# A change to a kernel

A Trainium2 kernel in raw Bass. Each change is traced through the code before it is run; then its result is given, and at the end why.

## The inputs

From the reference program:

~~~python
kernel_name = 'mk_conv_preact_d1_conv_nchw256_f8da57'
_drawn_inputs = setup_inputs
def setup_inputs(seed: int = 0):
    np.random.seed(seed)
    _w = jnp.asarray
    def _rec_inputs():
        import jax
        import jax.numpy as jnp
        _gk = jax.random.key(seed)
        x = 7.22e-05 + 1 * jax.random.normal(jax.random.fold_in(_gk, 1), (8, 256, 64, 64), jnp.float32)
        return x
    x = _rec_inputs()
    def _L0_conv_setup():
        import jax, jax.numpy as jnp
        import numpy as np
        H = 8
        DK = 64
        L = 64
        BN_EPS = 1e-05
        def calc_reindexing_tensor(l, Lr):
            x = jnp.arange(l)[:, None, None]
            i = jnp.arange(l)[None, :, None]
            r = jnp.arange(-(Lr - 1), Lr)[None, None, :]
            return ((i - x == r) & (jnp.abs(i - x) <= Lr)).astype(jnp.float32)
        key = jax.random.key(seed)
        ks = jax.random.split(key, 6)
        b, c, x, y = (8, 256, 64, 64)
        dim_hidden = H * DK
        return {'img': jax.random.normal(ks[0], (b, c, x, y), jnp.float32), 'w_qkv': jax.random.normal(ks[1], (dim_hidden * 3, c), jnp.float32) * 0.02, 'w_out': jax.random.normal(ks[2], (c, dim_hidden), jnp.float32) * 0.02, 'b_out': jnp.zeros((c,), jnp.float32), 'rel_rows': jax.random.normal(ks[3], (2 * L - 1, DK), jnp.float32), 'rel_columns': jax.random.normal(ks[4], (2 * L - 1, DK), jnp.float32), 'bn_gamma': jnp.ones((DK,), jnp.float32), 'bn_beta': jnp.zeros((DK,), jnp.float32)}
    _L0_conv_all = _L0_conv_setup()
    _L0_conv_in = {k: v for k, v in _L0_conv_all.items() if k in ('w_qkv', 'w_out', 'b_out', 'rel_rows', 'rel_columns', 'bn_gamma', 'bn_beta', )}
    del _L0_conv_all
    return {
        "x": x,
        "L0_conv_w_qkv": _L0_conv_in["w_qkv"],
        "L0_conv_w_out": _L0_conv_in["w_out"],
        "L0_conv_b_out": _L0_conv_in["b_out"],
        "L0_conv_rel_rows": _L0_conv_in["rel_rows"],
        "L0_conv_rel_columns": _L0_conv_in["rel_columns"],
        "L0_conv_bn_gamma": _L0_conv_in["bn_gamma"],
        "L0_conv_bn_beta": _L0_conv_in["bn_beta"],
    }
def setup_inputs(seed=0):
    import zlib
    import numpy as np
    out = dict(_drawn_inputs(seed))
    spreads = {'L0_conv_b_out': (0.0, 0.8), 'L0_conv_bn_gamma': (1.0, 0.2), 'L0_conv_bn_beta': (0.0, 0.1)}
    factors = {}
    for name, (base, spread) in spreads.items():
        noise = np.random.default_rng([zlib.crc32(name.encode()), seed]).standard_normal(out[name].shape)
        drawn = base * np.exp(spread * noise) if base else spread * noise
        out[name] = jnp.asarray(drawn.astype(out[name].dtype))
    for name, factor in factors.items():
        out[name] = (out[name] * factor).astype(out[name].dtype)
    return out
~~~

## The kernel

This version passes the check below. Parts that the changes do not touch are left out, as marked.

~~~python
from contextlib import ExitStack
import concourse.bass as bass
from concourse import mybir
F32 = mybir.dt.float32
F16 = mybir.dt.float16
ALU = mybir.AluOpType
ACT = mybir.ActivationFunctionType
AX = mybir.AxisListType
P = 128
GN_EPS = 1e-5
BN_EPS = 1e-5
TINY = 1e-30
# ... lines 13 to 16 left out
YB = 2
XB = 2
def attention_kernel(nc, x, w_qkv_t, w_out_t, b_out, rel_rows_t, rel_cols_t, gamma, beta,
                     ident_in, group_in, parity_in, out):
    NB, C, H, W = x.shape
    CC = C // P
    DK = rel_rows_t.shape[0]
    HID = w_out_t.shape[0]
    HP = HID // P
    PIX = H * W
    HALF = W // 2
    NT = NB * HP
    NREL = 2 * W - 1
    assert DK == 64 and H == 64 and W == 64 and CC == 2 and HP == 4
    x_chunks = x.rearrange("b (c p) h w -> b c p (h w)", p=P)
# ... lines 32 to 38 stand in the diff
        order = [("kv", 0, i) for i in range(KV)] if first else []
        for hp in range(HP):
# ... lines 41 to 56 left out
    def at(b, key):
        if isinstance(b, int) and b == 0:
            return first_turn.index(key)
        kind, hp, i = key
        order = final_turn if isinstance(b, int) and b == NB - 1 else loop_turn
# ... lines 62 to 64 left out
    with ExitStack() as top:
        def sb(name, shape, dt, c=top):
            return c.enter_context(nc.sbuf_tensor(name, list(shape), dt))
        def ps(name, shape, c=top):
            return c.enter_context(nc.psum_tensor(name, list(shape), F32))
        def sem(name, c=top):
            return c.enter_context(nc.semaphore(name))
# ... lines 72 to 82 left out
        def load_y(sp, b, hp, pieces=range(8)):
            y_f = x_f[:, hp % 2, :].rearrange("p (e x) -> p e x", x=H)
            for k in pieces:
                h, e = k % 2, slice(k // 2 * 16, k // 2 * 16 + 16)
                sp.dma_start(y_f[h * 64:h * 64 + 64, e, :], y_dram[b * HP + hp].rearrange("g y h e x -> h (g y) e x")[h][:, e, :]
                             ).then_inc(y_in[hp % 2], 16)
# ... lines 89 to 95 left out
        p1 = ExitStack()
# ... lines 97 to 103 left out
        with ExitStack() as st, nc.Block() as block:
# ... lines 105 to 146 left out
            def _(dve):
# ... lines 148 to 173 left out
                for k, (src, hi, lo) in enumerate(((w_f[:, :, :], w_hi[:, :, :], w_lo[:, :, :]),
                                                   (rr_f[:, :], rr_hi[:, :], rr_lo[:, :]))):
                    dve.wait_ge(s_hi, k + 1)
                    dve.scalar_tensor_tensor(lo, src, inv_all[:, k:k + 1], hi,
                                             ALU.mult, ALU.subtract).then_inc(s_sc, 1)
                dve.wait_ge(s_hi, 3)
                dve.scalar_tensor_tensor(rc_rest[0:64, 0:NREL], rel_in[0:64, 1, :], inv_all[0:64, 2:3],
                                         rc_both[0:64, 0:NREL], ALU.mult, ALU.subtract).then_inc(s_sc, 1)
                dve.wait_ge(s_sc, 10)
            @block.scalar
            def _(act):
                act.wait_ge(s_sc, 2)
                for k, (src, hi) in enumerate(((w_f[:, :, :], w_hi[:, :, :]), (rr_f[:, :], rr_hi[:, :]),
                                               (rel_in[:, 1, :], rc_both[:, 0:NREL]))):
                    act.activation(hi, src, ACT.Copy, scale=inv_all[:, k:k + 1]).then_inc(s_hi, 1)
        with p1, nc.Block() as block:
            x_hi = sb("x_hi", [P, CC, 2, H, HALF], F16, p1)
            x_lo = sb("x_lo", [P, CC, 2, H, HALF], F16, p1)
            k_f = sb("k_f", [P, 2, HALF, P], F32, p1)
            p_hi = sb("p_hi", [P, HALF, P], F16, p1)
            p_lo = sb("p_lo", [P, HALF, P], F16, p1)
            VW = P + 2
            v_hi = sb("v_hi", [P, 2, HALF, VW], F16, p1)
            v_lo = sb("v_lo", [P, 2, HALF, VW], F16, p1)
            q_hi = sb("q_hi", [P, 2, H // XB, HALF, XB], F16, p1)
            q_lo = sb("q_lo", [P, 2, H // XB, HALF, XB], F16, p1)
            sx_hi = sb("sx_hi", [P, 2 * HALF, H], F16, p1)
            sx_lo = sb("sx_lo", [P, 2 * HALF, H], F16, p1)
            yst = sb("yst", [P, YST, 8, H], F32, p1)
# ... lines 203 to 206 left out
            diag = k_max[:, 1, :]
            negmax = sb("negmax", [P, P], F32, p1)
# ... lines 209 to 214 stand in the diff
            gs = sb("gs", [P, CC, 2], F32, p1)
            rstd = sb("rstd", [P, CC], F32, p1)
            nbias = sb("nbias", [P, CC], F32, p1)
            filled = sem("filled", p1)
# ... lines 219 to 237 left out
            ctx_out = sem("ctx_out", p1)
            ctx_st = sem("ctx_st", p1)
# ... lines 240 to 267 left out
            def x_piece(c, j):
                return x_f[:, c, j * XC:j * XC + XC].rearrange("p (x g y) -> p g x y", g=2, y=HALF)
            def turns(eng, turn):
                turn(0, first_turn)
                for b in range(1, NB - 1):
                    turn(b, loop_turn)
                turn(NB - 1, final_turn)
# ... lines 275 to 277 left out
            def _(sp):
                def load_x(index, c, quarter):
                    s = slice(quarter * XC, quarter * XC + XC)
                    sp.dma_start(x_f[:, c, s], x_chunks[index, c][:, s]).then_inc(x_in[c], 16)
                sp.sem_inc(q_st, 128)
                sp.sem_inc(ctx_st, 16)
                for s in range(YST):
                    sp.sem_inc(y_st[s], 16)
                def store_y(b, hp, i):
                    sp.wait_ge(freed, evacuated(b, ("yh", hp, i)))
                    k, g = i // 2, i % 2
# ... lines 289 to 296 stand in the diff
                        load_x(b + 1, 0, 0)
                    else:
                        sp.wait_ge(x_lo_done, NB * (CC * NXC))
                        for k in range(YST):
                            sp.wait_ge(y_st[k], 16 * (1 + 2 * YH // YST))
                        load_y(sp, 0, 0)
                        load_y(sp, 0, 1)
                    for hp in range(HP):
                        before = order is not first_turn or hp > 0
                        def store_q(h2):
                            sp.wait_ge(freed, evacuated(b, ("q", hp, Q - 1 if hp == HP - 1 else 4 * h2 + 3)))
                            for part, src in enumerate((q_hi, q_lo)):
                                for g in range(2):
                                    sp.dma_start(q_dram[b * HP + hp].rearrange("l d h g n -> l g h d n")[part, g, h2],
# ... lines 311 to 316 left out
                        def next_x(quarter):
                            if order is not final_turn and hp < CC and (hp, quarter) != (0, 0):
# ... lines 319 to 339 left out
                sp.wait_ge(q_st, 128 * (NT + 1))
                sp.wait_ge(ctx_st, 16 * (NT + 1))
                for s in range(YST):
                    sp.wait_ge(y_st[s], 16 * (NT * YH // YST + 1))
                for c in range(CC):
                    sp.wait_ge(x_in[c], 64 * NB)
            @block.tensor
            def _(pe):
                def pairs(outs, lhs, rhs, first, last, **kw):
                    for n, (a, m) in enumerate(TERMS):
                        mm = pe.matmul(outs, lhs[a], rhs[m], start=first and n == 0,
                                       stop=last and n == 2, **kw)
                    return mm
# ... lines 353 to 358 left out
                def context_piece(b, hp, piece):
                    t = b * HP + hp
# ... lines 361 to 367 stand in the diff
                                           (v_hi, v_lo)[m][:, hp % 2, y2, :],
                                           start=(y2 == 0 and k == 0), stop=(y2 == HALF - 1 and k == 2))
                    if piece == 7:
                        mm.then_inc(ctx_done, 1)
                def turn(b, order):
                    for n, (kind, hp, i) in enumerate(order):
# ... lines 374 to 376 left out
                        if kind == "kv":
# ... lines 378 to 380 left out
                            for j in range(2):
                                y2, c0 = 2 * i + j, (hp % HP) * P
                                for c in range(CC):
                                    mm = pairs(bank[:, r, j * 256:j * 256 + 256],
# ... lines 385 to 387 left out
                        elif kind == "q":
                            x0, h2 = q_item(hp, i)
                            for c in range(CC):
                                for k, (a, m) in enumerate(TERMS):
                                    for g in range(2):
                                        ww = (w_hi, w_lo)[a][:, c, hp * P + h2 * 64:hp * P + h2 * 64 + 64]
                                        mm = pe.matmul(bank[g * 64:g * 64 + 64, r, :], ww,
                                                       (x_hi, x_lo)[m][:, c, g, x0:x0 + 16, :],
                                                       start=(c == 0 and k == 0), stop=(c == CC - 1 and k == 2))
                        elif kind == "sx":
                            if i % 2 == 0:
                                pe.wait_ge(freed, evacuated(b, ("q", hp, i + 1 if hp == HP - 1 else 4 + i // 2)))
                            for j in range(8):
                                xx = 8 * i + j
                                for k, (a, m) in enumerate(TERMS):
                                    for g in range(2):
                                        mm = pe.matmul(bank[g * 64:g * 64 + 64, r, j * 64:j * 64 + 64],
# ... lines 405 to 407 left out
                        elif i % 2 == 0:
# ... lines 409 to 413 left out
                            for j in range(8):
                                y2 = 4 * i + j
                                for k, (a, m) in enumerate(TERMS):
                                    for g in range(2):
                                        half = slice(g * 64, g * 64 + 64)
                                        for h2 in range(2):
                                            own = slice(h2 * 64, h2 * 64 + 64)
                                            mm = pe.matmul(bank[own, banks[g], j * 64:j * 64 + 64],
# ... lines 422 to 424 left out
                                        if j == 7 and k == 2 and g == 0:
                                            mm.then_inc(filled, 1)
                        if kind != "yh" or i % 2 == 0:
                            mm.then_inc(filled, 1)
# ... lines 429 to 451 left out
            def _(act):
                def split_x(nth, piece):
                    act.wait_ge(x_norm, nth * 8 + piece * CC + 1)
                    act.activation(x_hi[:, 0, :, piece * XR:piece * XR + XR, :], x_piece(0, piece),
                                   ACT.Copy).then_inc(x_hi_a, 1)
# ... lines 457 to 459 left out
                def turn(b, order):
                    for n, (kind, hp, i) in enumerate(order):
# ... lines 462 to 470 left out
                        act.wait_ge(filled, at(b, (kind, hp, i)) + 1)
                        if kind == "kv":
                            v = src.rearrange("p (j t n) -> p j t n", j=2, t=2)
                            act.activation(k_f[:, hp % 2, 2 * i:2 * i + 2, :], v[:, :, 0, :], ACT.Copy)
                            act.activation(v_hi[:, hp % 2, 2 * i:2 * i + 2, 0:P], v[:, :, 1, :],
                                           ACT.Copy).then_inc(hi_done, 1)
                        elif kind == "q":
                            x0, h2 = q_item(hp, i)
                            act.activation(q_hi[:, h2, x0 // XB:(x0 + 16) // XB, :, :],
                                           src.rearrange("p (a x y) -> p a y x", x=XB, y=HALF),
                                           ACT.Copy).then_inc(hi_done, 1)
                        elif kind == "sx":
                            act.activation(sx_hi[:, :, 8 * i:8 * i + 8], src.rearrange("p (x h) -> p h x", x=8),
                                           ACT.Copy).then_inc(hi_done, 1)
                        else:
                            act.activation(yst[:, i % YST, :, :].rearrange("p y x -> p (y x)"), src,
                                           ACT.Copy).then_inc(hi_done, 1)
                        for h, j in chain(order, n):
# ... lines 489 to 494 left out
                            if j in P_HI_AT:
# ... lines 496 to 498 left out
                                s = slice(8 * c4, 8 * c4 + 8)
                                act.activation(p_hi[:, s, :], k_f[:, h % 2, s, :], ACT.Copy).then_inc(p_hi_done, 1)
                        if kind == "q" and hp == HP - 1 and i % 2 == 1 and order is not final_turn:
                            split_x(b + 1, i // 2)
                turns(act, turn)
            def context_out(dve, t):
# ... lines 505 to 515 stand in the diff
                dve.memset(v_hi[:, 1, :, P:VW], 1.0).then_inc(init, 1)
                dve.memset(v_lo[:, 0, :, P:VW], 0.0).then_inc(init, 1)
                dve.memset(v_lo[:, 1, :, P:VW], 0.0).then_inc(init, 1)
                dve.sem_inc(freed, BANKS)
                dve.sem_inc(ctx_out, 1)
# ... lines 521 to 547 left out
                def gn_scale(nth):
# ... lines 549 to 552 left out
                    for c in range(CC):
                        dve.tensor_scalar(rstd[:, c:c + 1], gs[:, c, 0:1], gs[:, c, 0:1], gs[:, c, 1:2],
                                          ALU.mult, ALU.subtract).then_inc(bn_done, 1)
# ... lines 556 to 572 left out
                def split_x(nth, j):
# ... lines 574 to 577 left out
                    dve.tensor_tensor(x_lo[:, 0, :, s, :], x_piece(0, j), x_hi[:, 0, :, s, :],
                                      ALU.subtract).then_inc(x_lo_done, 1)
# ... lines 580 to 588 left out
                def turn(b, order):
                    for n, (kind, hp, i) in enumerate(order):
# ... lines 591 to 593 left out
                        if kind == "kv":
                            v = src.rearrange("p (j t n) -> p j t n", j=2, t=2)
                            dve.tensor_tensor(v_lo[:, hp % 2, 2 * i:2 * i + 2, 0:P], v[:, :, 1, :],
                                              v_hi[:, hp % 2, 2 * i:2 * i + 2, 0:P], ALU.subtract).then_inc(freed, 1)
# ... lines 598 to 622 left out
                        elif kind == "q":
                            x0, h2 = q_item(hp, i)
                            own = slice(x0 // XB, (x0 + 16) // XB)
                            dve.tensor_tensor(q_lo[:, h2, own, :, :], src.rearrange("p (a x y) -> p a y x", x=XB, y=HALF),
                                              q_hi[:, h2, own, :, :], ALU.subtract).then_inc(freed, 1)
                        elif kind == "sx":
                            s = slice(8 * i, 8 * i + 8)
                            dve.tensor_tensor(sx_lo[:, :, s], src.rearrange("p (x h) -> p h x", x=8), sx_hi[:, :, s],
                                              ALU.subtract).then_inc(freed, 1)
# ... lines 632 to 662 left out
            def _(pool):
                def split_x(nth, j):
                    pool.wait_ge(x_hi_b, nth * NXC + (j + 1))
                    s = slice(j * XR, j * XR + XR)
                    pool.tensor_tensor(x_lo[:, 1, :, s, :], x_piece(1, j), x_hi[:, 1, :, s, :],
                                       ALU.subtract).then_inc(x_lo_done, 1)
# ... lines 669 to 680 left out
                def split_p(t, slot, j):
                    pool.wait_ge(p_hi_done, t * 4 + (j + 1))
                    s = slice(8 * j, 8 * j + 8)
                    pool.tensor_tensor(p_lo[:, s, :], k_f[:, slot, s, :], p_hi[:, s, :],
                                       ALU.subtract).then_inc((p_lo_a, p_lo_b)[j // 2], 1)
                def turn(b, order):
                    for n, (kind, hp, i) in enumerate(order):
                        if (kind, hp, i) == ("yh", 1, YH - 1) and order is not final_turn:
# ... lines 689 to 693 left out
                                split_p(b * HP + h, h % 2, P_LO_AT[j])
                        if kind == "yh" and hp == HP - 2 and i % 2 == 1 and order is not final_turn:
# ... lines 696 to 702 stand in the diff
                done = 0
                for i in range(0, RO, 2):
                    if hp == 0 and not first and i in (2, 6):
                        order += [("pr", -1, (4 if i == 2 else 6) * CC + u) for u in range(2 * CC)]
                    if hp == HP - 1 and not final and i in (2, 6):
                        order += [("pr", 0, (0 if i == 2 else 2 * CC) + u) for u in range(2 * CC)]
                    if not (final and hp == HP - 1):
                        order += [("sy", hp + 1, j) for j in range(done, SY_BEFORE[i // 2])]
                        done = SY_BEFORE[i // 2]
                    order += [("ro", hp, i), ("ro", hp, i + 1)]
                    if final and hp == HP - 1 and i >= 2:
                        order += [("pr", 0, CC * (i - 2) + u) for u in range(2 * CC)]
            return order + ([("pr", 0, u) for u in range(PR - 2 * CC, PR)] if final else [])
        first_turn2, loop_turn2, final_turn2 = turn2_of(first=True), turn2_of(), turn2_of(final=True)
        NF2 = len(loop_turn2)
        SHIFT2 = len(first_turn2) - NF2
        assert NF2 % BANKS2 == 0
        def at2(b, key):
            if isinstance(b, int) and b == 0:
                return first_turn2.index(key)
            kind, hp, i = key
            order = final_turn2 if isinstance(b, int) and b == NB - 1 else loop_turn2
            if kind == "sy" and hp == 0:
                return b * NF2 + (SHIFT2 + loop_turn2.index((kind, HP, i)) - NF2)
            return b * NF2 + (SHIFT2 + order.index(key))
        def evacuated2(b, key):
            return at2(b, key) + (BANKS2 + 1)
        def bank_of2(order, n):
            return (n if order is first_turn2 else n + SHIFT2) % BANKS2
        def turns2(eng, turn):
            turn(0, first_turn2)
            for b in range(1, NB - 1):
                turn(b, loop_turn2)
            turn(NB - 1, final_turn2)
        YC = 4
        XY = H // YC
# ... lines 739 to 745 stand in the diff
            yb_hi = sb("yb_hi", [P, H // YB, 2, DK, YB], F16, p2)
            yb_lo = sb("yb_lo", [P, H // YB, 2, DK, YB], F16, p2)
            sy_hi = sb("sy_hi", [P, 2, H, W], F16, p2)
            sy_lo = sb("sy_lo", [P, 2, H, W], F16, p2)
            o_hi = sb("o_hi", [P, HP, PIX], F16, p2)
# ... lines 751 to 757 stand in the diff
            wo_f = x_res[:, 0:2, :].rearrange("p s (h c) -> p (s h) c", c=C)
            st = x_res[:, 2, 0:2 * DK].rearrange("p (s e) -> p s e", s=2)
            ev = sb("ev", [P, 2], F32, p2)
            var = sb("var", [P, 1], F32, p2)
            mul = sb("mul", [P, 1], F32, p2)
            nadd = sb("nadd", [P, 1], F32, p2)
            y_norm_by = ones[:, :].rearrange("p (s e) -> p s e", s=2)
            y_mul, y_add = y_norm_by[:, 0, :], y_norm_by[:, 1, :]
            filled = sem("filled2", p2)
            hi_done = sem("hi_done2", p2)
            freed = sem("freed2", p2)
            w_in = sem("w_in", p2)
            stat = sem("stat", p2)
            stat_ps = sem("stat_ps", p2)
# ... lines 772 to 800 stand in the diff
                    sp.dma_start(x_res[:, u % XS, :], x_chunks[b + image, m][:, nn * BANK:(nn + 1) * BANK]
# ... lines 802 to 836 stand in the diff
                                    sp.wait_ge(w_split, 3)
                                for u in range(i - 5, i - 3):
# ... lines 839 to 842 left out
                            if hp == 0 and i == 3 and order is not first_turn2:
                                for u in range(12, PR):
                                    load_residual(b, -1, u)
                    if order is final_turn2:
# ... lines 847 to 849 left out
                for s in range(XS):
                    sp.wait_ge(out_st[s], 16 * (NB * PR // XS + 1))
            @block.tensor
            def _(pe):
# ... lines 854 to 859 left out
                def turn(b, order):
                    for n, (kind, hp, i) in enumerate(order):
                        t = b * HP + hp
                        r = bank_of2(order, n)
                        pe.wait_ge(freed, at2(b, (kind, hp, i)) + 1)
                        if order is first_turn2 and r == SMALL and n < BANKS2:
# ... lines 866 to 872 stand in the diff
                                    for h in range(2):
                                        mm = pe.matmul(bank[h * 64:h * 64 + 64, r, j * 64:j * 64 + 64],
                                                       table[:, W - 1 - y:W - 1 - y + 64],
                                                       q2[:, hp % 2, h, y // HALF, :, y % HALF, :],
                                                       start=k == 0, stop=k == 1)
                        elif kind == "ro":
# ... lines 879 to 889 stand in the diff
                                for j in range(2):
# ... lines 891 to 902 stand in the diff
                                    mm = pe.matmul(bank[:, banks[j // 8], j % 8 * 64:j % 8 * 64 + 64],
                                                   (yb_hi, yb_lo)[a][:, xx // YB, :, :, xx % YB].rearrange("p h e -> p (h e)"),
                                                   (sy_hi, sy_lo)[m][:, hp % 2, xx, :], start=False,
                                                   stop=(j % 8 == 7 and k == 2), skip_group_check=True)
                                if j % 8 == 7:
                                    mm.then_inc(filled, 1)
                            continue
                        else:
                            m, nn = i % CC, i // CC
                            if order is first_turn2 and i == 0:
                                pe.wait_ge(w_split, 3)
                            if hp == 0 and m == 0:
                                pe.wait_ge(freed, evacuated2(b, ("ro", HP - 1, nn)))
                            if hp == -1 and m == 0:
                                pe.wait_ge(freed, b * NF2 + (SHIFT2 + loop_turn2.index(("ro", HP - 1, nn)) - NF2 + BANKS2 + 1))
                            for h in range(HP):
                                for k, (a, mo) in enumerate(TERMS):
                                    mm = pe.matmul(bank[:, r, :], (wo_hi, wo_lo)[a][:, h, m * P:m * P + P],
                                                   (o_hi, o_lo)[mo][:, h, nn * BANK:(nn + 1) * BANK],
                                                   start=(h == 0 and k == 0), stop=(h == HP - 1 and k == 2))
                        mm.then_inc(filled, 1)
# ... lines 924 to 948 stand in the diff
                        t = b * HP + hp
                        src = bank[:, bank_of2(order, n), :]
                        if kind == "pr":
# ... lines 952 to 954 left out
                        else:
                            act.wait_ge(filled, at2(b, (kind, hp, i)) + 1)
# ... lines 957 to 974 stand in the diff
                        for u in range(PR - LATER, PR):
                            store(b, 0, u)
                turns2(act, turn)
            @block.vector
            def _(dve):
                dve.memset(cb_rest[64:128, :, :, :], 0.0).then_inc(init, 1)
                dve.sem_inc(freed, BANKS2)
                dve.wait_ge(stat_ps, 1)
                dve.tensor_scalar(ev[:, :], small_ps[:, 0:2], 0.5 / NB, None, ALU.mult).then_inc(stat, 1)
                dve.wait_ge(stat, 1)
                dve.scalar_tensor_tensor(var[:, :], ev[:, 0:1], ev[:, 0:1], ev[:, 1:2],
                                         ALU.mult, ALU.subtract).then_inc(stat, 1)
# ... lines 987 to 997 left out
                dve.scalar_tensor_tensor(nadd[:, :], ev[:, 0:1], mul[:, 0:1], bet[:, :],
                                         ALU.mult, ALU.subtract).then_inc(stat, 1)
# ... lines 1000 to 1003 left out
                dve.tensor_scalar(y_norm_by[:, :, :].rearrange("p s e -> p (s e)"), small_ps[:, P:2 * P], 0.5, None,
                                  ALU.mult).then_inc(stat, 1)
# ... lines 1006 to 1015 stand in the diff
                    dve.wait_ge(y_in[0], 128)
                    dve.tensor_tensor(yy, yy, y_mul[:, :].unsqueeze(2).to_broadcast([P, DK, XY]),
                                      ALU.mult).then_inc(y_norm_b, 1)
# ... lines 1019 to 1033 stand in the diff
                        dve.wait_ge(hi_done, at2(b, (kind, hp, i)) + 1)
                        src = bank[:, bank_of2(order, n), :]
                        if kind == "sy":
# ... lines 1037 to 1057 stand in the diff
                                                  ALU.mult).then_inc(w_split, 1)
                                dve.wait_ge(w_split, 1)
                                dve.tensor_copy(wo_hi[:, :, :], wo_f[:, :, :]).then_inc(w_split, 1)
                                dve.wait_ge(w_split, 2)
                                dve.tensor_tensor(wo_lo[:, :, :], wo_f[:, :, :], wo_hi[:, :, :],
                                                  ALU.subtract).then_inc(w_split, 1)
                        else:
# ... lines 1065 to 1070 stand in the diff
                pool.wait_ge(stat, 5)
                pool.tensor_tensor(var[:, :], var[:, :], minus_half[:, 0:1], ALU.pow).then_inc(root, 1)
                pool.wait_ge(stat, 10)
                def normalise(b, hp, pieces):
                    t = b * HP + hp
                    pool.wait_ge(y_in[hp % 2], (b * 2 + (hp // 2 + 1)) * 128)
                    for c in pieces:
                        yy = y_f[:, hp % 2, :, c * XY:(c + 1) * XY]
                        pool.tensor_tensor(yy, yy, y_mul[:, :].unsqueeze(2).to_broadcast([P, DK, XY]),
                                           ALU.mult).then_inc(y_norm, 1)
# ... lines 1081 to 1094 stand in the diff
    import concourse.bacc as bacc
    from concourse.bass_utils import run_bass_kernel_spmd
# ... lines 1097 to 1110 left out
    args = [nc.dram_tensor(n, a.shape, mybir.dt.from_np(a.dtype), kind="ExternalInput").ap()
            for n, a in arrays.items()]
    out = nc.dram_tensor("out", arrays["x"].shape, F32, kind="ExternalOutput").ap()
# ... lines 1114 to 1116 left out
~~~

## The check

Each version is built for the chip and then run in the instruction-level simulator with its race detector on. The run must end, and the outputs must be finite and agree with the reference within bounds. A version can fail by a data race, a semaphore race, a deadlock, NaN or inf, wrong values, a read of memory that it has not written, or a refusal by the build. The simulator fills memory that was never written with NaN and refuses most reads of bytes that still belong to an earlier tile.

## Change 1, to the kernel above

~~~diff
--- before.py
+++ after.py
@@ -32,7 +32,7 @@
     out_chunks = out.rearrange("b (c p) h w -> b c p (h w)", p=P)
     q_dram = nc.dram_tensor("q_scratch", (NT, 2, DK, 2, 2, H * HALF), F16, kind="Internal").ap()
     y_dram = nc.dram_tensor("y_scratch", (NT, 2, HALF, 2, DK, H), F32, kind="Internal").ap()
-    c_dram = nc.dram_tensor("ctx_scratch", (NT, P, DK), F32, kind="Internal").ap()
+    c_dram = nc.dram_tensor("ctx_scratch", (NT, 2, P, DK), F16, kind="Internal").ap()
     TERMS = ((0, 0), (0, 1), (1, 0))
     KV, Q, SX, YH = 16, 8, 8, 8
     def turn_of(first=False, final=False):
@@ -209,6 +209,7 @@
             colmax = sb("colmax", [P, 1], F32, p1)
             cden = sb("cden", [P, 1], F32, p1)
             cst = sb("cst", [P, DK], F32, p1)
+            cst_parts = sb("cst_parts", [P, 2, DK], F16, p1)
             bn6 = sb("bn6", [P, CC, 8, 6], F32, p1)
             mv = sb("mv", [P, CC, 2], F32, p1)
             spare = sb("spare", [P, 2], F32, p1)
@@ -289,8 +290,8 @@
                     sp.dma_start(y_dram[b * HP + hp, g, 8 * k:8 * k + 8].rearrange("y h e x -> (h e) y x"),
                                  yst[:, i % YST, :, :]).then_inc(y_st[i % YST], 16)
                 def store_context(t):
-                    sp.wait_ge(ctx_out, t * 3 + 4)
-                    sp.dma_start(c_dram[t], cst[:, :]).then_inc(ctx_st, 16)
+                    sp.wait_ge(ctx_out, t * 5 + 6)
+                    sp.dma_start(c_dram[t].rearrange("k p e -> p k e"), cst_parts[:, :, :]).then_inc(ctx_st, 16)
                 def turn(b, order):
                     if order is not final_turn:
                         sp.wait_ge(x_lo_done, (b + 1) * (CC * NXC))
@@ -361,7 +362,7 @@
                     if piece == 0:
                         pe.wait_ge(p_lo_a, t * 2 + 2)
                         pe.wait_ge(p_lo_b, t * 2 + 2)
-                        pe.wait_ge(ctx_out, t * 3 + 1)
+                        pe.wait_ge(ctx_out, t * 5 + 1)
                     for y2 in range(4 * piece, 4 * piece + 4):
                         for k, (a, m) in enumerate(TERMS):
                             mm = pe.matmul(ctx_ps[:, 0:VW], (p_hi, p_lo)[a][:, y2, :],
@@ -505,11 +506,15 @@
                 dve.wait_ge(ctx_done, t + 2)
                 dve.wait_ge(ctx_st, t * 16 + 16)
                 dve.reciprocal(cden[:, :], ctx_ps[:, P:P + 1]).then_inc(ctx_out, 1)
-                dve.wait_ge(ctx_out, t * 3 + 2)
+                dve.wait_ge(ctx_out, t * 5 + 2)
                 for g in range(2):
                     s = slice(g * 64, g * 64 + 64)
                     dve.tensor_scalar(cst[s, :], ctx_ps[s, g * 64:g * 64 + 64], cden[s, 0:1], factors[s, 0:1],
                                       ALU.mult, ALU.mult).then_inc(ctx_out, 1)
+                dve.wait_ge(ctx_out, t * 5 + 4)
+                dve.tensor_copy(cst_parts[:, 0, :], cst[:, :]).then_inc(ctx_out, 1)
+                dve.wait_ge(ctx_out, t * 5 + 5)
+                dve.tensor_tensor(cst_parts[:, 1, :], cst[:, :], cst_parts[:, 0, :], ALU.subtract).then_inc(ctx_out, 1)
             @block.vector
             def _(dve):
                 dve.memset(v_hi[:, 0, :, P:VW], 1.0).then_inc(init, 1)
@@ -696,7 +701,7 @@
                             split_x(b + 1, i // 2)
                 turns(pool, turn)
         SY, RO, PR = 8, 8, CC * 8
-        SY_BEFORE = (0, 2, 5, 8)
+        SY_BEFORE = (0, 0, 4, 8)
         def turn2_of(first=False, final=False):
             order = [("sy", 0, i) for i in range(SY)] if first else []
             for hp in range(HP):
@@ -739,7 +744,17 @@
         XA = XY // YB
         XS = 4
         DVE_NORM = (3,)
-        FIRST_SPLITS = {("sy", 5): (0,), ("sy", 7): (1,), ("ro", 1): (2, 3)}
+        FIRST_SPLITS = {("sy", 5): ((0, 0), (0, 1)), ("sy", 7): ((1, 0), (1, 1)),
+                        ("ro", 1): ((2, 0), (2, 1), (3, 0), (3, 1))}
+        SPLITS = {("ro", 1): ((0, 0),), ("ro", 2): ((0, 1),), ("ro", 3): ((1, 0),), ("sy", 0): ((1, 1),),
+                  ("ro", 5): ((2, 0),), ("sy", 4): ((2, 1),), ("ro", 7): ((3, 0), (3, 1))}
+        LO_DVE = 2 * (YC - 1)
+        def splits(b, order, kind, hp, i):
+            out = [(b * HP, 0, c, h) for c, h in FIRST_SPLITS.get((kind, i), ()) if order is first_turn2 and hp == 0]
+            done = hp if kind == "ro" else hp - 1
+            if kind != "pr" and done >= 0 and (order is not final_turn2 or done + 1 < HP):
+                out += [(b * HP + done + 1, done + 1, c, h) for c, h in SPLITS.get((kind, i), ())]
+            return out
         with ExitStack() as p2, nc.Block() as block:
             q2 = sb("q2", [P, 2, 2, 2, H // XB, HALF, XB], F16, p2)
             y_f = x_f[:, :, :].rearrange("p s (e x) -> p s e x", x=H)
@@ -751,7 +766,6 @@
             o_lo = sb("o_lo", [P, HP, PIX], F16, p2)
             wo_hi = sb("wo_hi", [P, HP, C], F16, p2)
             wo_lo = sb("wo_lo", [P, HP, C], F16, p2)
-            c_f = sb("c_f", [P, 2, DK], F32, p2)
             cb_both = sb("cb_both", [P, 2, 2, DK], F16, p2)
             cb_rest = sb("cb_rest", [P, 2, 2, DK], F16, p2)
             x_res = sb("x_res", [P, XS, BANK], F32, p2)
@@ -772,29 +786,30 @@
             root = sem("root", p2)
             init = sem("init2", p2)
             q_in = [sem(f"q_in{s}", p2) for s in range(2)]
-            c_in = sem("c_in", p2)
+            c_in = [sem(f"c_in{s}", p2) for s in range(2)]
+            content_done = sem("content_done", p2)
             x_in = [sem(f"xr_in{s}", p2) for s in range(XS)]
             y_norm = sem("y_norm", p2)
             y_norm_b = sem("y_norm_b", p2)
             yb_hi_done = sem("yb_hi_done", p2)
             yb_lo_done = sem("yb_lo_done", p2)
-            cb_hi_done = sem("cb_hi_done", p2)
-            cb_lo_done = sem("cb_lo_done", p2)
+            yb_lo_pool = sem("yb_lo_pool", p2)
             out_st = [sem(f"out_st{s}", p2) for s in range(XS)]
             w_split = sem("w_split", p2)
             @block.sync
             def _(sp):
-                def load_q(b, hp, part_of_x, h):
-                    a = H // XB // 2
+                def load_q(b, hp, c):
+                    x0 = c * XY
                     for part in range(2):
                         rows = slice(part * 64, part * 64 + 64)
-                        sp.dma_start(q2[rows, hp % 2, h, :, part_of_x * a:(part_of_x + 1) * a, :, :].rearrange("p g a y x -> p g (a y x)"),
-                                     q_dram[b * HP + hp, part, :, h, :, part_of_x * (PIX // 4):(part_of_x + 1) * (PIX // 4)]
-                                     ).then_inc(q_in[hp % 2], 16)
+                        sp.dma_start(q2[rows, hp % 2, :, :, x0 // XB:(x0 + XY) // XB, :, :].rearrange("p h g a y x -> p (h g) (a y x)"),
+                                     q_dram[b * HP + hp].rearrange("l d h g n -> l d (h g) n")
+                                     [part, :, :, x0 * HALF:(x0 + XY) * HALF]).then_inc(q_in[hp % 2], 16)
                 def load_context(b, hp):
+                    parts = c_dram[b * HP + hp].rearrange("k (h d) e -> k d h e", h=2)
                     for part in range(2):
-                        sp.dma_start(c_f[part * 64:part * 64 + 64, :, :],
-                                     c_dram[b * HP + hp].rearrange("(h d) e -> d h e", h=2)).then_inc(c_in, 16)
+                        sp.dma_start(cb_both[part * 64:part * 64 + 64, hp % 2, :, :], parts[0]).then_inc(c_in[hp % 2], 16)
+                    sp.dma_start(cb_rest[0:64, hp % 2, :, :], parts[1]).then_inc(c_in[hp % 2], 16)
                 def load_residual(b, image, u):
                     m, nn = u % CC, u // CC
                     sp.wait_ge(out_st[u % XS], b * (PR // XS * 16) + (image * (PR // XS) + u // XS + 1) * 16)
@@ -802,35 +817,27 @@
                                  ).then_inc(x_in[u % XS], 16)
                 for s in range(XS):
                     sp.sem_inc(out_st[s], 16)
-                for k in range(4):
-                    load_q(0, 0, k // 2, k % 2)
+                for c in range(YC):
+                    load_q(0, 0, c)
                 load_context(0, 0)
-                for k in range(4):
-                    load_q(0, 1, k // 2, k % 2)
-                sp.wait_ge(cb_lo_done, 1)
+                for c in range(YC):
+                    load_q(0, 1, c)
                 load_context(0, 1)
                 sp.dma_start(wo_f, w_out_t.rearrange("(a p) n -> p a n", p=P)).then_inc(w_in, 16)
-                sp.wait_ge(yb_lo_done, 2 * YC)
-                load_y(sp, 0, 2, range(2))
                 def turn(b, order):
                     for hp in range(HP):
                         more = order is not final_turn2 or hp + 2 < HP
                         for i in range(RO):
                             if i % 2 == 1:
-                                sp.wait_ge(filled, at2(b, ("ro", hp, i)) + 1)
+                                sp.wait_ge(content_done, (b * HP + hp) * (RO // 2) + (i // 2 + 1))
                             if i % 2 == 1 and more:
-                                if i in (3, 5):
-                                    load_q(b, hp + 2, 0, i // 2 - 1)
-                                if i == 7:
-                                    for h in range(2):
-                                        load_q(b, hp + 2, 1, h)
-                                if i < 7:
-                                    load_y(sp, b, hp + 2, range(i + 1, i + 3))
-                            if i == RO - 1 and (order is not final_turn2 or hp + 3 < HP):
-                                sp.wait_ge(yb_lo_done, (b * HP + (hp + 2)) * (2 * YC))
-                                load_y(sp, b, hp + 3, range(2))
-                            if i == 1 and more:
-                                sp.wait_ge(cb_lo_done, b * HP + (hp + 2))
+                                load_q(b, hp + 2, i // 2)
+                            if i in (3, 5) and more:
+                                if i == 3:
+                                    sp.wait_ge(yb_lo_done, (b * HP + (hp + 1)) * LO_DVE)
+                                    sp.wait_ge(yb_lo_pool, (b * HP + (hp + 1)) * 2)
+                                load_y(sp, b, hp + 2, range(2 * i - 6, 2 * i - 2))
+                            if i == RO - 1 and more:
                                 load_context(b, hp + 2)
                             if hp == HP - 2 and i >= 5 and i % 2 == 1:
                                 if order is first_turn2 and i == 5:
@@ -866,7 +873,7 @@
                             pe.wait_ge(stat, 10)
                         if kind == "sy":
                             if i == 0:
-                                pe.wait_ge(q_in[hp % 2], (b * 2 + (hp // 2 + 1)) * 128)
+                                pe.wait_ge(q_in[hp % 2], (b * 2 + (hp // 2 + 1)) * (32 * YC))
                             for j in range(8):
                                 y = 8 * i + j
                                 for k, table in enumerate((rc_both, rc_rest)):
@@ -879,11 +886,14 @@
                             if i == 0:
                                 if order is first_turn2 and hp == 0:
                                     pe.wait_ge(init, 5)
-                                pe.wait_ge(cb_lo_done, t + 1)
+                                pe.wait_ge(c_in[hp % 2], (b * 2 + (hp // 2 + 1)) * 48)
                                 pe.wait_ge(freed, evacuated2(b, ("sy", hp, SY - 1)))
                             if i % 2 == 1:
                                 continue
-                            pe.wait_ge(yb_lo_done, t * (2 * YC) + (i + 2))
+                            if i < RO - 2:
+                                pe.wait_ge(yb_lo_done, t * LO_DVE + (i + 2))
+                            else:
+                                pe.wait_ge(yb_lo_pool, t * 2 + 2)
                             pe.wait_ge(freed, at2(b, (kind, hp, i)) + 2)
                             banks = (r, (r + 1) % BANKS2)
                             def content(k, context):
@@ -891,12 +901,13 @@
                                     both = bank[:, banks[j], :].rearrange("p (a x g y) -> p g a x y", x=XB, g=2, y=HALF)
                                     for g in range(2):
                                         for h in range(2):
-                                            pe.matmul(both[h * 64:h * 64 + 64, g], context[:, hp % 2, h, :],
-                                                      q2[:, hp % 2, h, g, 4 * (i + j):4 * (i + j) + 4, :, :]
-                                                      .rearrange("p a y x -> p a x y"),
-                                                      start=(g == 0 and k == 0), stop=False, skip_group_check=True)
+                                            mm = pe.matmul(both[h * 64:h * 64 + 64, g], context[:, hp % 2, h, :],
+                                                           q2[:, hp % 2, h, g, 4 * (i + j):4 * (i + j) + 4, :, :]
+                                                           .rearrange("p a y x -> p a x y"),
+                                                           start=(g == 0 and k == 0), stop=False, skip_group_check=True)
+                                return mm
                             content(0, cb_both)
-                            content(1, cb_rest)
+                            content(1, cb_rest).then_inc(content_done, 1)
                             for j in range(16):
                                 xx = 8 * i + j
                                 for k, (a, m) in enumerate(TERMS):
@@ -924,25 +935,20 @@
                 turns2(pe, turn)
             @block.scalar
             def _(act):
-                def split_context(t, hp):
-                    act.wait_ge(c_in, t * 32 + 32)
-                    act.activation(cb_both[:, hp % 2, :, :], c_f[:, :, :], ACT.Copy).then_inc(cb_hi_done, 1)
-                def split_piece(t, hp, c):
-                    if isinstance(t, int) and t == 0 and c in DVE_NORM:
+                def split_piece(t, hp, c, h):
+                    if t == 0 and c in DVE_NORM:
                         act.wait_ge(y_norm_b, 2 * (c - DVE_NORM[0]) + 2)
                     else:
                         act.wait_ge(y_norm, t * (2 * YC) + (2 * c + 2))
-                    for h in range(2):
-                        own = slice(h * 64, h * 64 + 64)
-                        act.activation(yb_hi[own, c * XA:(c + 1) * XA, h, :, :],
-                                       y_f[own, hp % 2, :, c * XY:(c + 1) * XY].rearrange("p e (a x) -> p a e x", x=YB),
-                                       ACT.Copy).then_inc(yb_hi_done, 1)
+                    own = slice(h * 64, h * 64 + 64)
+                    act.activation(yb_hi[own, c * XA:(c + 1) * XA, h, :, :],
+                                   y_f[own, hp % 2, :, c * XY:(c + 1) * XY].rearrange("p e (a x) -> p a e x", x=YB),
+                                   ACT.Copy).then_inc(yb_hi_done, 1)
                 def store(b, image, u):
                     m, nn = u % CC, u // CC
                     act.wait_ge(freed, evacuated2(b, ("pr", image, u)))
                     act.dma_start(out_chunks[b + image, m][:, nn * BANK:(nn + 1) * BANK],
                                   x_res[:, u % XS, :]).then_inc(out_st[u % XS], 16)
-                split_context(0, 0)
                 LATER = 3
                 def turn(b, order):
                     for n, (kind, hp, i) in enumerate(order):
@@ -957,18 +963,10 @@
                         if kind == "sy":
                             act.activation(sy_hi[:, hp % 2, :, 8 * i:8 * i + 8],
                                            src.rearrange("p (y x) -> p x y", y=8), ACT.Copy).then_inc(hi_done, 1)
-                            if hp == 0 and (kind, i) in FIRST_SPLITS:
-                                split_piece(0, 0, FIRST_SPLITS[kind, i][0])
                         elif kind == "ro":
                             act.activation(o_hi[:, hp, i * BANK:(i + 1) * BANK], src, ACT.Copy).then_inc(hi_done, 1)
-                            if order is not final_turn2 or hp + 1 < HP:
-                                if i == 0:
-                                    split_context(t + 1, hp + 1)
-                                if order is first_turn2 and hp == 0:
-                                    for c in FIRST_SPLITS.get((kind, i), ()):
-                                        split_piece(0, 0, c)
-                                if i % 2 == 1:
-                                    split_piece(t + 1, hp + 1, i // 2)
+                        for piece in splits(b, order, kind, hp, i):
+                            split_piece(*piece)
                         if n >= LATER and order[n - LATER][0] == "pr":
                             store(b, order[n - LATER][1], order[n - LATER][2])
                     if order is final_turn2:
@@ -1006,10 +1004,6 @@
                 for tile in (yb_hi, yb_lo):
                     dve.memset(tile[0:64, :, 1, :, :], 0.0).then_inc(init, 1)
                     dve.memset(tile[64:128, :, 0, :, :], 0.0).then_inc(init, 1)
-                def split_context(t, hp):
-                    dve.wait_ge(cb_hi_done, t + 1)
-                    dve.tensor_tensor(cb_rest[0:64, hp % 2, :, :], c_f[0:64, :, :], cb_both[0:64, hp % 2, :, :],
-                                      ALU.subtract).then_inc(cb_lo_done, 1)
                 def normalise_first(c):
                     yy = y_f[:, 0, :, c * XY:(c + 1) * XY]
                     dve.wait_ge(stat, 10)
@@ -1019,15 +1013,13 @@
                     dve.wait_ge(y_norm_b, 2 * (c - DVE_NORM[0]) + 1)
                     dve.tensor_tensor(yy, yy, y_add[:, :].unsqueeze(2).to_broadcast([P, DK, XY]),
                                       ALU.add).then_inc(y_norm_b, 1)
-                def split_piece(t, hp, c):
+                def split_piece(t, hp, c, h):
                     s = slice(c * XA, (c + 1) * XA)
-                    for h in range(2):
-                        own = slice(h * 64, h * 64 + 64)
-                        dve.wait_ge(yb_hi_done, t * (2 * YC) + (2 * c + h + 1))
-                        dve.tensor_tensor(yb_lo[own, s, h, :, :],
-                                          y_f[own, hp % 2, :, c * XY:(c + 1) * XY].rearrange("p e (a x) -> p a e x", x=YB),
-                                          yb_hi[own, s, h, :, :], ALU.subtract).then_inc(yb_lo_done, 1)
-                split_context(0, 0)
+                    own = slice(h * 64, h * 64 + 64)
+                    dve.wait_ge(yb_hi_done, t * (2 * YC) + (2 * c + h + 1))
+                    dve.tensor_tensor(yb_lo[own, s, h, :, :],
+                                      y_f[own, hp % 2, :, c * XY:(c + 1) * XY].rearrange("p e (a x) -> p a e x", x=YB),
+                                      yb_hi[own, s, h, :, :], ALU.subtract).then_inc(yb_lo_done, 1)
                 def turn(b, order):
                     for n, (kind, hp, i) in enumerate(order):
                         t = b * HP + hp
@@ -1037,21 +1029,11 @@
                             s = slice(8 * i, 8 * i + 8)
                             dve.tensor_tensor(sy_lo[:, hp % 2, :, s], src.rearrange("p (y x) -> p x y", y=8),
                                               sy_hi[:, hp % 2, :, s], ALU.subtract).then_inc(freed, 1)
-                            if hp == 0 and i == 3:
+                            if order is first_turn2 and hp == 0 and i == 3:
                                 normalise_first(DVE_NORM[0])
-                            if hp == 0 and (kind, i) in FIRST_SPLITS:
-                                split_piece(0, 0, FIRST_SPLITS[kind, i][0])
                         elif kind == "ro":
                             s = slice(i * BANK, (i + 1) * BANK)
                             dve.tensor_tensor(o_lo[:, hp, s], src, o_hi[:, hp, s], ALU.subtract).then_inc(freed, 1)
-                            if order is not final_turn2 or hp + 1 < HP:
-                                if i == 0:
-                                    split_context(t + 1, hp + 1)
-                                if order is first_turn2 and hp == 0:
-                                    for c in FIRST_SPLITS.get((kind, i), ()):
-                                        split_piece(0, 0, c)
-                                if i % 2 == 1:
-                                    split_piece(t + 1, hp + 1, i // 2)
                             if order is first_turn2 and hp == 0 and i == RO - 1:
                                 dve.wait_ge(w_in, 16)
                                 dve.tensor_scalar(wo_f[:, :, :], wo_f[:, :, :], inv_all[:, 3:4], None,
@@ -1065,6 +1047,9 @@
                             dve.wait_ge(filled, at2(b, (kind, hp, i)) + 1)
                             dve.scalar_tensor_tensor(x_res[:, i % XS, :], src, factors[:, 2:3],
                                                      x_res[:, i % XS, :], ALU.mult, ALU.add).then_inc(freed, 1)
+                        for piece in splits(b, order, kind, hp, i):
+                            if piece[2] < YC - 1:
+                                split_piece(*piece)
                 turns2(dve, turn)
             @block.gpsimd
             def _(pool):
@@ -1081,14 +1066,28 @@
                         pool.wait_ge(y_norm, t * (2 * YC) + (2 * c + 1))
                         pool.tensor_tensor(yy, yy, y_add[:, :].unsqueeze(2).to_broadcast([P, DK, XY]),
                                            ALU.add).then_inc(y_norm, 1)
+                def split_last(t, hp, passes):
+                    c = YC - 1
+                    pool.wait_ge(y_norm, passes)
+                    s = slice(c * XA, YC * XA)
+                    for h in range(2):
+                        own = slice(h * 64, h * 64 + 64)
+                        pool.wait_ge(yb_hi_done, t * (2 * YC) + (2 * c + h + 1))
+                        pool.tensor_tensor(yb_lo[own, s, h, :, :],
+                                           y_f[own, hp % 2, :, c * XY:(c + 1) * XY].rearrange("p e (a x) -> p a e x", x=YB),
+                                           yb_hi[own, s, h, :, :], ALU.subtract).then_inc(yb_lo_pool, 1)
+                        pool.wait_ge(yb_lo_pool, t * 2 + (h + 1))
                 normalise(0, 0, range(DVE_NORM[0]))
                 pool.wait_ge(y_norm, 2 * DVE_NORM[0])
                 pool.sem_inc(y_norm, 2 * len(DVE_NORM))
-                for hp in range(1, HP):
-                    normalise(0, hp, range(YC))
-                for b in range(1, NB):
-                    for hp in range(HP):
-                        normalise(b, hp, range(YC))
+                split_last(0, 0, 2 * YC)
+                for t in range(1, NT):
+                    b, hp = t // HP, t % HP
+                    normalise(b, hp, range(2))
+                    if t > 1:
+                        split_last(t - 1, (hp - 1) % HP, t * (2 * YC) + 4)
+                    normalise(b, hp, range(2, YC))
+                split_last(NT - 1, HP - 1, NT * (2 * YC))
 def kernel(x, L0_conv_w_qkv, L0_conv_w_out, L0_conv_b_out, L0_conv_rel_rows, L0_conv_rel_columns,
            L0_conv_bn_gamma, L0_conv_bn_beta):
     import numpy as np
~~~

### Trace

1. Hunks in diff order.
   - `c_dram` becomes (NT, 2, P, DK) fp16. `cst_parts` [P, 2, DK] fp16 is new.
   - `store_context` waits for `t * 5 + 6` and stores `cst_parts`. PE waits for `ctx_out` `t * 5 + 1`.
   - `context_out` gains a copy and a subtract, each incrementing `ctx_out`.
   - `SY_BEFORE` becomes (0, 0, 4, 8). `SPLITS`, `LO_DVE` = 6 and `splits()` are new.
   - `c_f`, `cb_hi_done` and `cb_lo_done` go. `c_in` becomes two semaphores; `content_done` and `yb_lo_pool` are new.
   - `load_q` moves by x quarter. `load_context` writes `cb_both` and `cb_rest` directly.
   - The SP turn waits on `content_done`; `load_y` runs at i = 3 and 5; the context load moves to i = 7.
   - PE waits change to `32 * YC`, `c_in` multiples of 48, `LO_DVE`, and `yb_lo_pool`.
   - ACT and DVE split one half-piece at a time. Pool takes the lo split of piece 3.

2. `ctx_out`. It starts at 1. Per t: reciprocal (t*5+2), two `tensor_scalar` (t*5+4), `tensor_copy` (t*5+5), `tensor_tensor` (t*5+6). The waits are +2, +4, +5, and the store's +6. For t=0 that is 2, 4, 5, 6; for t=1 it is 7, 9, 10, 11. PE at t=1 wants 6, all of t=0. The copy reads `cst` only after both halves. Could `cst_parts` be rewritten under its store? `dve.wait_ge(ctx_st, t * 16 + 16)` at the head of `context_out` needs the initial 16 plus t stores, so no.

3. Layout. The store maps (k p e -> p k e) onto [128, 2, 64]. The load splits p into (h d), giving [64, 2, 64] per k, matching `cb_both[rows, slot, :, :]`. Hi goes to both row halves and lo to `cb_rest[0:64]`; rows 64:128 keep the memset zeros, which `init` 5 covers (1 + 4 memsets). Dtypes are fp16 on both sides, so no DMA cast. The values are the same fp16 hi and remainder as before. Space grows by 256 B in the first phase and shrinks in the second; the first total needs omitted lines, so no sum is formed.

4. `load_q`. `q2` has strides h 4096, g 2048, a 64, so (h g) merges and 8 values of a give 512 contiguous elements. The source slice `x0 * HALF` = 512c matches a = 8c. Each call adds 32; four give 128, the PE wait. Can a quarter be overwritten too early? Content for pair i=2c reads a = 8c..8c+7 (`4 * (i + j)`, j = 0, 1). SP loads c = i // 2 after `content_done` ≥ 4(b*HP+hp)+c+1: values 1, 2, 3, 4 for hp 0. `sy` for the same hp reads every a, but comes earlier on PE, and the Trainium skill's TensorE page states that MATMULs complete in program order. One increment on the last content matmul therefore covers them.

5. `load_context(b, hp + 2)` at i=7 follows the fourth content pair, after which slot hp%2 has no reader. `c_in` gets 48 per load; PE waits 48, 96 and so on per slot. The next load of a slot cannot begin before that wait has passed, so no later increments can meet it.

6. New order per hp: ro0 ro1 ro2 ro3 sy0-3 ro4 ro5 sy4-7 ro6 ro7, with pr groups before ro2 and ro6 where present. ro pairs stay adjacent, and the count is unchanged, so the `NF2` arithmetic holds. `sy_hi` for hp+1 uses the other slot, last read by hp-1.

7. Splits for t+1: ro1 (0,0), ro2 (0,1), ro3 (1,0), sy0 (1,1), ro5 (2,0), sy4 (2,1), ro7 (3,0), (3,1). This order matches `yb_hi_done` = 8t+2c+h+1. Is `yb_hi` piece c still being read? Piece c covers x 16c..16c+15, which pair ro 2c, 2c+1 reads; each write comes after the `filled` wait of ro 2c+1 or a later item. For `sy` hp is one ahead, and `done = hp if kind == "ro" else hp - 1` corrects it; hp=4 in a non-final turn gives done=3, t=b*4+4. The initial sy has done=-1, so only `FIRST_SPLITS` apply. Final hp 3 yields none.

8. DVE counts. Six increments per t. PE waits 6t+2, 6t+4, 6t+6 at i = 0, 2, 4, matching pieces 0, 1, 2. At i=6 it waits `yb_lo_pool` 2t+2. Two tiles' increments do not mix, since each semaphore has one incrementing engine.

9. Pool at the start. Three pieces give `y_norm` 6, then the increment makes 8. `split_last(0, 0, 8)` waits `yb_hi_done` 7 and 8. ACT produces these at first-turn ro1, before the t=1 (0,0) piece in the same list, and that piece needs `y_norm` 10. Does Pool waiting for ACT close a cycle? No: the own wait of ACT's 7 and 8 is only for `y_norm_b` 2 from DVE at sy3, and ACT's earlier pieces need no more of Pool than `y_norm` 6. Piece 3's DVE-written data reaches Pool through that chain.

10. Pool later. At t=2, two pieces bring `y_norm` to 20, and `split_last(1, 1, 20)` matches `t * (2 * YC) + 4`. It needs `yb_hi_done` 15 and 16, from ACT at ro7 of hp 0. For t=4, (0-1)%4 = 3 selects slot 1, right for t=3. The last call waits NT*8. The output is SBUF, and both inputs are SBUF with equal start partitions 0 or 64, as Pool requires.

11. Deadlock question: PE ro6 of t needs `split_last(t)`, which follows two normalised pieces of t+1, so `y_in` of t+1. SP loaded those during hp = t-1 at i = 3 and 5, after `content_done`, `yb_lo_done` 6t and `yb_lo_pool` 2t. Those values concern t-1 and need `y_in` of t, one step earlier. The chain descends to the first-phase loads of t=0, 1. The final t has no successor and is split directly.

12. Overwrite of `y_f`. Readers of slot hp%2 are ACT, DVE and Pool. The wait pair (6(t+1), 2(t+1)) ends both lo readers, and each lo followed its hi. Pieces 0..3 then 4..7 add 128 together. The removed startup wait and load of two pieces are replaced by these full loads.

13. Residual loads. SP now reaches them earlier, but `load_residual` still waits `out_st` for its slot, and `w_split` 3 still guards `wo_f`. At hp 0, i=3 the store of pr 11 is issued at sy0, the third item after it. That item needs the q load and `y_norm` of the next t, both begun in the previous hp. Some residual lines for hp 3 are left out; nothing printed ties them to the removed `filled` wait.

14. Weighing. No fault was found in counts, layouts or the cross-engine chain. The riskiest new access is the early overwrite of a `q2` quarter, closed by `sp.wait_ge(content_done, ...)`; next is Pool's lo split, closed by the `yb_lo_pool` waits on PE and SP. The forecast is a pass, with residual doubt over omitted lines and first-phase space.

Verdict before the run: it passes the check (chance of passing: 87 in 100).

### Result

The version passed the check. It also gave the right result on a Trainium2 chip.

## Why change 1 passed

A near version failed with a data race:

~~~text
RaceCondition: Serialization hazard (Pool instruction with Q7 core 0 reading SBUF partitions 64-79 then Pool instruction with Q7 core 4 reading SBUF partitions 64-79): the earlier instruction is Pool instruction #313 and engine Pool is only synchronized with Pool instructions through #311 when the current instruction issues; two Q7 cores both reading, or both writing, the same 16 SBUF partitions at the same time can corrupt data and hang the Pool engine (seen on trn2 hardware). Make the Pool engine wait for the earlier instruction's completion before it issues the current one.
Earlier instruction:
[cut]
~~~

From that version to this one:

~~~diff
--- before.py
+++ after.py
@@ -1067,6 +1067,7 @@
                         pool.tensor_tensor(yy, yy, y_add[:, :].unsqueeze(2).to_broadcast([P, DK, XY]),
                                            ALU.add).then_inc(y_norm, 1)
-                def split_last(t, hp):
+                def split_last(t, hp, passes):
                     c = YC - 1
+                    pool.wait_ge(y_norm, passes)
                     s = slice(c * XA, YC * XA)
                     for h in range(2):
@@ -1076,15 +1077,16 @@
                                            y_f[own, hp % 2, :, c * XY:(c + 1) * XY].rearrange("p e (a x) -> p a e x", x=YB),
                                            yb_hi[own, s, h, :, :], ALU.subtract).then_inc(yb_lo_pool, 1)
+                        pool.wait_ge(yb_lo_pool, t * 2 + (h + 1))
                 normalise(0, 0, range(DVE_NORM[0]))
                 pool.wait_ge(y_norm, 2 * DVE_NORM[0])
                 pool.sem_inc(y_norm, 2 * len(DVE_NORM))
-                split_last(0, 0)
+                split_last(0, 0, 2 * YC)
                 for t in range(1, NT):
                     b, hp = t // HP, t % HP
                     normalise(b, hp, range(2))
                     if t > 1:
-                        split_last(t - 1, (hp - 1) % HP)
+                        split_last(t - 1, (hp - 1) % HP, t * (2 * YC) + 4)
                     normalise(b, hp, range(2, YC))
-                split_last(NT - 1, HP - 1)
+                split_last(NT - 1, HP - 1, NT * (2 * YC))
 def kernel(x, L0_conv_w_qkv, L0_conv_w_out, L0_conv_b_out, L0_conv_rel_rows, L0_conv_rel_columns,
            L0_conv_bn_gamma, L0_conv_bn_beta):
~~~

The riskiest place is Pool's switch between full-width `normalise` and the half-width subtracts in `split_last`. By the settled core map, cores count from the operand's start partition: in `normalise` (start 0) core 4 serves partitions 64-79, while in the `h = 1` subtract (start 64) core 0 serves them. The rule that decides, from the message, is that two Q7 cores must not both read, or both write, the same 16 partitions at once. The skill's GPSIMD page adds that consecutive Pool instructions are no barrier between cores.

Leaving the subtract, `pool.wait_ge(yb_lo_pool, t * 2 + (h + 1))` reaches 2t+2 before the next `normalise`. The near version lacked it. Its message has core 0, then core 4, on 64-79. #313 is likely the `h = 1` subtract of `split_last(0, 0)`, and the later one the first multiply of `normalise(0, 1, range(2))`; "through #311" fits the older `y_norm` wait for 6 followed by two unwaited subtracts.

Entering, `pool.wait_ge(y_norm, passes)` covers the opposite order: 8 at first, 8t+4 in the loop (20 at t = 2), `NT * 8` last. That direction alone was not run.

The trace in hindsight. The outcome was right, but the deciding hazard was never tested. Step 10 came closest: it matched 20 to `t * (2 * YC) + 4` and noted "equal start partitions 0 or 64, as Pool requires", and did not ask which core serves 64-79. Step 14 credited the `yb_lo_pool` waits "on PE and SP"; Pool's own wait is what the near version lacked.

Step 6, "New order per hp", fails for the final turn's last hp: it has no `sy` and puts `pr` after each ro pair from i = 2. Step 11, "follows two normalised pieces of t+1", fails at t = 0, where `split_last(0, 0, 2 * YC)` precedes the loop. Neither changes the outcome. The pass settles step 3's space and step 13's left-out residual lines.

To carry over. When half-partition instructions starting at partition 64 are added to a Pool stream of 128-partition ones, work out which Q7 core serves each 16 partitions and require a completion wait or an explicit drain on Pool at both switches, even where the two instructions share no data dependence.
